# A change to a kernel

A Trainium2 kernel in Tile for eight cores. Each change is traced through the code before it is run; then its result is given, and at the end why.

## The inputs

From the reference program:

~~~python
kernel_name = 'mk_adj_ffn_d1_adj_r2_20ecc3'
~~~

The reference program's inputs, by name, type and shape, before any split over the cores:

~~~text
x: bfloat16 [128, 128, 128]
adj: bfloat16 [128, 128, 128]
L0_gnn_e_weight: bfloat16 [128, 128]
L0_gnn_Wx: bfloat16 [128, 128]
L0_gnn_Wh: bfloat16 [128, 128]
L0_gnn_b: bfloat16 [128]
L0_ffn_gate_w: bfloat16 [128, 16]
L0_ffn_gate_b: bfloat16 [16]
L0_ffn_w1: bfloat16 [16, 128, 256]
L0_ffn_b1: bfloat16 [16, 256]
L0_ffn_w2: bfloat16 [16, 256, 128]
L0_ffn_b2: bfloat16 [16, 128]
L0_ffn_gamma: bfloat16 [128]
L0_ffn_beta: bfloat16 [128]
~~~

## The kernel

This version passes the check below.

~~~python
import contextlib
from concourse import mybir, masks
import concourse.bass as bass
BF = mybir.dt.bfloat16
F32 = mybir.dt.float32
ALU = mybir.AluOpType
ACTF = mybir.ActivationFunctionType
ENG = mybir.EngineType
NB = 16
L = 128
D = 128
NE = 16
S = 8
NCH = L // S
SP_ = 32
NA = 10
NXP = 5
NSEM = 16
def input_shard_spec():
    cores = ("core_a", "core_b", "hbm")
    return {"x": (cores, None, None), "adj": (cores, None, None)}
def kernel(tc, ins, outs):
    nc = tc.nc
    x, adj = ins["x"], ins["adj"]
    out = outs[0]
    st = contextlib.ExitStack()
    with st:
        st.enter_context(tc.manual_schedule())
        cst = st.enter_context(tc.tile_pool(name="cst", bufs=1))
        wk = st.enter_context(tc.tile_pool(name="wk", bufs=3))
        big = st.enter_context(tc.tile_pool(name="big", bufs=3))
        hp = st.enter_context(tc.tile_pool(name="hp", bufs=5))
        dr = st.enter_context(tc.tile_pool(name="dr", bufs=3, space=bass.MemoryType.DRAM))
        ppx = st.enter_context(tc.tile_pool(name="ppx", bufs=2, space=bass.MemoryType.PSUM))
        ppz = st.enter_context(tc.tile_pool(name="ppz", bufs=3, space=bass.MemoryType.PSUM))
        ppo = st.enter_context(tc.tile_pool(name="ppo", bufs=2, space=bass.MemoryType.PSUM))
        ppt = st.enter_context(tc.tile_pool(name="ppt", bufs=1, space=bass.MemoryType.PSUM))
        x_l = cst.tile([128, NB, D], BF, name="x_l")
        g_l = cst.tile([128, NB, L], BF, name="g_l")
        ew = cst.tile([128, 128], BF, name="ew")
        wx = cst.tile([128, 128], BF, name="wx")
        wh = cst.tile([128, 128], BF, name="wh")
        bvec = cst.tile([128, 1], BF, name="bvec")
        gw = cst.tile([128, NE], BF, name="gw")
        b2 = cst.tile([128, D], BF, name="b2")
        gam = cst.tile([128, D], BF, name="gam")
        bet = cst.tile([128, D], BF, name="bet")
        gbt = cst.tile([128, NE], BF, name="gbt")
        w1 = cst.tile([128, NE, 256], BF, name="w1")
        w1a = cst.tile([128, NE, 256], BF, name="w1a")
        x_t = cst.tile([128, NCH, D], BF, name="x_t")
        w2 = cst.tile([128, NE, 2, D], BF, name="w2")
        def ld_x(c):
            def f():
                nc.sync.dma_start(out=x_t[:, c, :], in_=x[:, c * S:(c + 1) * S, :].rearrange("b t d -> b (t d)"))
            return f
        for q in range(4):
            bs = slice(q * 4, q * 4 + 4)
            nc.sync.dma_start(out=x_l[:, bs, :], in_=x[bs].rearrange("b l d -> l b d"))
            nc.sync.dma_start(out=g_l[:, bs, :], in_=adj[bs].rearrange("b l d -> l b d"))
        nc.scalar.dma_start(out=ew[:], in_=ins["L0_gnn_e_weight"][:, :])
        nc.scalar.dma_start(out=wx[:], in_=ins["L0_gnn_Wx"][:, :])
        warm = cst.tile([128, 1], F32, name="warm")
        nc.vector.memset(warm[:], 0.0)
        nc.scalar.activation(warm[:], warm[:], ACTF.Tanh)
        nc.sync.dma_start(out=wh[:], in_=ins["L0_gnn_Wh"][:, :])
        nc.sync.dma_start(out=bvec[:], in_=ins["L0_gnn_b"][:].rearrange("(p o) -> p o", o=1))
        nc.sync.dma_start(out=w1[:], in_=ins["L0_ffn_w1"].rearrange("e h f -> h e f"))
        nc.sync.dma_start(out=gw[:], in_=ins["L0_ffn_gate_w"][:, :])
        for c in range(4):
            ld_x(c)()
        nc.sync.dma_start(out=w1a[127:128, :, :], in_=ins["L0_ffn_b1"].rearrange("(o e) f -> o e f", o=1))
        nc.sync.dma_start(out=gbt[:], in_=ins["L0_ffn_gate_b"][:].partition_broadcast(128))
        nc.sync.dma_start(out=bet[:], in_=ins["L0_ffn_beta"][:].partition_broadcast(128))
        nc.sync.dma_start(out=w2[:], in_=ins["L0_ffn_w2"].rearrange("e (a p) h -> p e a h", p=128))
        nc.vector.memset(b2[:], 0.0)
        nc.sync.dma_start(out=b2[0:NE, :], in_=ins["L0_ffn_b2"][:, :])
        nc.sync.dma_start(out=gam[:], in_=ins["L0_ffn_gamma"][:].partition_broadcast(128))
        for c in range(4, 8):
            ld_x(c)()
        idf = cst.tile([128, 128], F32, name="idf")
        masks.make_identity(nc, idf[:])
        half = cst.tile([128, 4], F32, name="half")
        nc.gpsimd.memset(half[:], 0.5)
        nhalf = cst.tile([128, 1], F32, name="nhalf")
        nc.gpsimd.memset(nhalf[:], -0.5)
        h0 = cst.tile([128, NB], BF, name="h0")
        nc.vector.memset(h0[:], 0.0)
        ones = cst.tile([128, 512], BF, name="ones")
        nc.vector.memset(ones[:], 1.0)
        Gp = [cst.tile([128, 128], BF, name=f"Gp{i}") for i in range(2)]
        xa = [cst.tile([128, 128], BF, name=f"xa{i}") for i in range(2)]
        for i in range(2):
            nc.vector.memset(Gp[i][:], 0.0)
            nc.vector.memset(xa[i][:], 1.0)
        cmat = cst.tile([128, 128], BF, name="cmat")
        nc.vector.tensor_scalar(cmat[:], idf[:], 1.0 / 128, None, ALU.subtract)
        idb = cst.tile([128, 128], BF, name="idb")
        nc.vector.tensor_copy(idb[:], idf[:])
        amat = cst.tile([128, 128], BF, name="amat")
        nc.gpsimd.affine_select(out=amat[:], in_=idb[:], compare_op=ALU.is_ge, fill=-1.0, base=126,
                                pattern=[[0, 128]], channel_multiplier=-1)
        rmat = cst.tile([128, 128], BF, name="rmat")
        nc.vector.tensor_copy(rmat[:], idb[:])
        nc.vector.memset(rmat[:, 127:128], -1.0)
        nc.gpsimd.affine_select(out=rmat[:], in_=rmat[:], compare_op=ALU.is_ge, fill=0.0, base=126,
                                pattern=[[0, 128]], channel_multiplier=-1)
        bdiag = cst.tile([128, 128], BF, name="bdiag")
        igh = cst.tile([128, 128 + NE], BF, name="igh")
        nc.vector.tensor_copy(igh[:, 0:128], idf[:])
        gl = cst.tile([128, NE], BF, name="gl")
        W = cst.tile([128, 128], BF, name="W")
        xT = cst.tile([128, NCH, 128], BF, name="xT")
        P_sb = cst.tile([128, L, NB], BF, name="P_sb")
        def rsq(o, v):
            nc.gpsimd.tensor_scalar(o, v, 1e-5, None, ALU.add)
            nc.gpsimd.tensor_tensor(o, o, nhalf[:], ALU.pow)
        pst = {}
        def fuse_w():
            p_e = ppt.tile([128, 128], F32, name="pt", tag="pt")
            nc.tensor.matmul(p_e[:], lhsT=ew[:], rhs=cmat[:], start=True, stop=True)
            ewT = cst.tile([128, 128], BF, name="ewT")
            nc.scalar.copy(ewT[:], p_e[:])
            p_w = ppt.tile([128, 128], F32, name="pt", tag="pt")
            nc.tensor.matmul(p_w[:], lhsT=ewT[:], rhs=wx[:], start=True, stop=True)
            nc.scalar.copy(W[:], p_w[:])
        def prep_stats(q):
            mv = wk.tile([128, 4, 2], F32, name="mv", bufs=4)
            sums = wk.tile([128, 4], F32, name="sums", bufs=4)
            rs = wk.tile([128, 4], F32, name="rs", bufs=4)
            pst[q] = mv, sums, rs
            stt = wk.tile([128, 4, 6], F32, name="stt", bufs=4)
            for j in range(4):
                nc.vector.bn_stats(stt[:, j, :], x_l[:, q * 4 + j, :])
            for j in range(4):
                nc.vector.bn_aggr(mv[:, j, :], stt[:, j, :])
            nc.gpsimd.tensor_scalar(rs[:], mv[:, :, 1], 1e-5, None, ALU.add)
            nc.gpsimd.tensor_tensor(rs[:], rs[:], half[:], ALU.pow)
            for j in range(4):
                junk = wk.tile([128, L], BF, name="junk")
                nc.scalar.activation(junk[:], g_l[:, q * 4 + j, :], ACTF.Copy, accum_out=sums[:, j:j + 1])
        def prep_agg(q):
            bs = slice(q * 4, q * 4 + 4)
            mv, sums, rs = pst[q]
            ri = wk.tile([128, 4], F32, name="ri", bufs=4)
            nc.vector.scalar_tensor_tensor(ri[:], sums[:], 1e-7, rs[:], ALU.max, ALU.mult)
            rr = wk.tile([128, 4], F32, name="rr", bufs=4)
            nc.vector.reciprocal(rr[:], ri[:])
            pz = ppz.tile([128, 4, 128], F32, name="pz", tag="pz")
            xs = wk.tile([128, 4, D], BF, name="xs", bufs=4)
            nc.vector.tensor_tensor(xs[:], x_l[:, bs, :], rr[:].unsqueeze(2).to_broadcast([128, 4, D]), ALU.mult)
            for j in range(4):
                nc.tensor.matmul(pz[:, j, :], lhsT=xs[:, j, :], rhs=g_l[:, q * 4 + j, :], start=True, stop=True)
            if q < 3:
                nc.scalar.copy(P_sb[:, :, bs], pz[:].rearrange("p b m -> p m b"))
            else:
                nc.scalar.copy(P_sb[:, 0:SP_, bs], pz[:, :, 0:SP_].rearrange("p b m -> p m b"))
                nc.vector.tensor_copy(P_sb[:, SP_:, bs], pz[:, :, SP_:].rearrange("p b m -> p m b"))
        yT = {}
        psx = {}
        def scan_bias(k):
            def f():
                p = ppx.tile([128, SP_, NB], F32, name="px", tag="px")
                psx[k] = p
                nc.tensor.matmul(p[:], lhsT=bdiag[:], rhs=ones[:], start=True, stop=False, skip_group_check=True)
            return f
        def scan_pre(k, lo=0, hi=SP_):
            def f():
                nc.tensor.matmul(psx[k][:, lo:hi, :], lhsT=W[:], rhs=P_sb[:, k * SP_ + lo:k * SP_ + hi, :],
                                 start=False, stop=False, skip_group_check=True)
            return f
        prep_stats(0)
        prep_stats(1)
        fuse_w()
        prep_agg(0)
        prep_stats(2)
        prep_agg(1)
        prep_stats(3)
        nc.vector.tensor_scalar(bdiag[:], idf[:], bvec[:, 0:1], None, ALU.mult)
        scan_bias(0)()
        prep_agg(2)
        prep_agg(3)
        units, room, left = [], {}, {}
        LAT = {"PE": 210, "ACT": 185, "DVE": 190, "POOL": 130, "SP": 0}
        SAME = {"PE": 0, "ACT": 70, "DVE": 130, "POOL": 100, "SP": 0}
        COLD = 14000
        def add(name, eng, dur, prio, fn, deps=(), lat=None, make=(), use=()):
            units.append(dict(name=name, eng=eng, dur=dur, prio=prio, fn=fn, deps=list(deps),
                              lat=lat, make=list(make), use=list(use), idx=len(units)))
        HOLD = {"ACT": 80}
        def after(d, e, done):
            end, eng, lat = done[d]
            return end + (lat if lat is not None else SAME[eng] if e == eng else LAT[eng])
        def plan(free):
            done, where, pend = {}, {}, {e: [] for e in free}
            names = {u["name"] for u in units}
            avail = {p: [0] * n for p, n in room.items()}
            for u in units:
                assert all(d in names for d in u["deps"]), u
                pend[u["eng"]].append(u)
            for e in pend:
                pend[e].sort(key=lambda u: (u["prio"], u["idx"]))
            order = []
            while any(pend.values()):
                best = None
                for e, q in pend.items():
                    wait = None
                    for u in q[:240]:
                        if any(d not in done for d in u["deps"]):
                            continue
                        t = max([free[e]] + [after(d, e, done) for d in u["deps"]])
                        if any(not avail[p] for p, _, _ in u["make"]):
                            continue
                        t = max([t] + [min(avail[p]) for p, _, _ in u["make"]])
                        t = max(t, free[e])
                        if u["prio"] < 0 and wait is None:
                            wait = t
                        if e in HOLD and wait is not None and u["prio"] >= 0 and t < wait < t + u["dur"] - HOLD[e]:
                            continue
                        k = (t, u["prio"], u["idx"])
                        if best is None or k < best[0]:
                            best = (k, u)
                assert best is not None, "no unit can start"
                (t, _, _), u = best
                e = u["eng"]
                pend[e].remove(u)
                for p, inst, n in u["make"]:
                    avail[p].remove(min(avail[p]))
                    left[inst] = [n, p, 0]
                dur = u["dur"] * (1.7 if e == "PE" and t < COLD else 1)
                free[e] = t + dur
                done[u["name"]] = (t + dur, e, u["lat"])
                end = t + dur + LAT[e]
                for inst in u["use"]:
                    r = left[inst]
                    r[0] -= 1
                    r[2] = max(r[2], end)
                    if r[0] == 0:
                        avail[r[1]].append(r[2])
                order.append((t, len(order), u))
            order.sort(key=lambda o: o[:2])
            return order
        room.update(pz=3, pt=1, po=2, h=6, xs=3, wbc=5, px=1)
        left["px", 0] = [SP_, "px", 0]
        def aug_gate():
            p = ppt.tile([128, NE], F32, name="pt", tag="pt")
            nc.tensor.matmul(p[:], lhsT=cmat[:], rhs=gw[:], start=True, stop=True)
            nc.vector.tensor_copy(igh[:, 128:], p[:])
            nc.vector.tensor_tensor(gl[:], p[:], igh[:, 128:], ALU.subtract)
        env = {c: {} for c in range(NCH)}
        tmp = {}
        def aug_w1(e):
            def mm():
                tmp["aug", e] = ppz.tile([128, 256], F32, name="pz", tag="pz")
                nc.tensor.matmul(tmp["aug", e][:], lhsT=amat[:], rhs=w1[:, e, :], start=True, stop=True)
            def ev():
                nc.scalar.copy(w1a[0:127, e, :], tmp["aug", e][0:127, :])
            i = (e - NA) % NE
            add(("aug", e), "PE", 125, 200 + i * 500, mm, [("s", i)], make=[("pz", ("aug", e), 1)])
            add(("w1a", e), "ACT", 263, 500 + i * 500, ev, [("aug", e), ("y", i)], use=[("aug", e)])
        def tr_x(i):
            def mm():
                p = tmp["trx", i] = ppz.tile([128, 4, 128], BF, name="pz", tag="pz")
                for j in range(4):
                    nc.tensor.transpose(p[:, j, :], x_t[:, 4 * i + j, :], idb[:])
            def ev():
                nc.vector.tensor_copy(xT[:, 4 * i:4 * i + 4, :], tmp["trx", i][:])
            at = 9000 + 6000 * i if i else -100
            deps = [("ld", c) for c in range(4 * i, 4 * i + 4) if c >= 8] + ([("s", 18)] if i else [])
            add(("trx", i), "PE", 264, at, mm, deps, make=[("pz", ("trx", i), 1)])
            add(("xT", i), "DVE", 331, at, ev, [("trx", i)], use=[("trx", i)])
        def scan_units():
            for k in range(1, L // SP_):
                at = 454 * SP_ * k
                add(("sb", k), "PE", 263, at - 6000, scan_bias(k), make=[("px", ("px", k), SP_)])
                add(("sp", k), "PE", 263, at - 6000, scan_pre(k), [("sb", k)])
            def step(t):
                c, tl = divmod(t, S)
                def mm():
                    if tl == 0:
                        yT[c] = cst.tile([128, NB, S], BF, name=f"yT{c}")
                    pc, ptl = divmod(t - 1, S)
                    hprev = yT[pc][:, :, ptl] if t else h0[:]
                    nc.tensor.matmul(psx[t // SP_][:, t % SP_, :], lhsT=wh[:], rhs=hprev, start=False, stop=True,
                                     skip_group_check=True)
                def act():
                    nc.scalar.activation(yT[c][:, :, tl], psx[t // SP_][:, t % SP_, :], ACTF.Tanh)
                k = t // SP_
                add(("s", t), "PE", 25, -1000 + t, mm, ([("y", t - 1)] if t else []) + ([("sp", k)] if k else []))
                add(("y", t), "ACT", 64, -1000 + t, act, [("s", t)], use=[("px", k)])
            for t in range(L):
                step(t)
        ev = [dr.tile([8, 128, D], BF, name=f"ev{c}", bufs=1) for c in range(NCH)]
        osb = [cst.tile([128, D], BF, name=f"osb{c}") for c in range(NCH)]
        cc = st.enter_context(tc.collective(replica_groups=[list(range(8))],
                                            shared_outs=[e[:] for e in ev], sems=NSEM))
        def stage_a(c, at):
            e_ = env[c]
            def a0():
                p = ppt.tile([128, 128 + NE], F32, name="pt", tag="pt")
                yf = yT[c][:].rearrange("p b t -> p (b t)")
                pg = p[:, 128:]
                nc.tensor.matmul(p[:], lhsT=yf, rhs=igh[:], start=True, stop=False, skip_group_check=True)
                nc.tensor.matmul(pg, lhsT=yf, rhs=gl[:], start=False, stop=False, skip_group_check=True)
                nc.tensor.matmul(pg, lhsT=xT[:, c, :], rhs=igh[:, 128:], start=False, stop=False, skip_group_check=True)
                nc.tensor.matmul(pg, lhsT=xT[:, c, :], rhs=gl[:], start=False, stop=True, skip_group_check=True)
                e_["p"] = p
            def a1():
                x1 = e_["x1"] = wk.tile([128, D], F32, name="x1", bufs=5)
                nc.vector.tensor_tensor(x1[:], e_["p"][:, 0:128], x_t[:, c, :], ALU.add)
            def a1b():
                pg = e_["pg"] = wk.tile([128, NE], F32, name="pg", bufs=5)
                nc.scalar.copy(pg[:], e_["p"][:, 128:])
            def a2():
                stt = e_["st"] = wk.tile([128, 6], F32, name="st1", bufs=5)
                nc.vector.bn_stats(stt[:], e_["x1"][:])
            def a3():
                mv = e_["mv"] = wk.tile([128, 2], F32, name="mv1", bufs=5)
                nc.vector.bn_aggr(mv[:], e_["st"][:])
            def a4():
                r = e_["r"] = wk.tile([128, 1], F32, name="r1", bufs=5)
                rsq(r[:], e_["mv"][:, 1:2])
            def a4b():
                e_["x1b"] = wk.tile([128, D], F32, name="x1b", bufs=8)
                nc.gpsimd.tensor_tensor(e_["x1b"][:], e_["x1"][:], bet[:], ALU.add)
            def a5():
                lg = e_["lg"] = wk.tile([128, NE], F32, name="lg", bufs=5)
                nc.vector.scalar_tensor_tensor(lg[:], e_["pg"][:], e_["r"][:, 0:1], gbt[:], ALU.mult, ALU.add)
            def a6():
                mx = e_["mx"] = wk.tile([128, 8], F32, name="mx", bufs=5)
                nc.vector.max(mx[:], e_["lg"][:])
            def a7():
                nc.vector.tensor_scalar(xa[c % 2][:, 0:127], e_["x1"][:, 0:127], e_["mv"][:, 0:1], e_["r"][:, 0:1],
                                        ALU.subtract, ALU.mult)
            def a8():
                ctr = e_["ctr"] = wk.tile([128, 1], F32, name="ctr", bufs=5)
                mx = e_["mx"]
                nc.vector.tensor_scalar(ctr[:], mx[:, 0:1], mx[:, 1:2], -0.5, ALU.add, ALU.mult)
            def a9():
                msk = e_["msk"] = wk.tile([128, NE], F32, name="msk", bufs=5)
                nc.vector.tensor_scalar(msk[:], e_["lg"][:], e_["mx"][:, 1:2], 0.5, ALU.is_ge, ALU.mult)
            def a10():
                th = e_["th"] = wk.tile([128, NE], F32, name="th", bufs=5)
                nc.scalar.activation(th[:], e_["lg"][:], ACTF.Tanh, bias=e_["ctr"][:, 0:1])
            def a11():
                nc.vector.scalar_tensor_tensor(Gp[c % 2][:, 0:NE], e_["th"][:], 1.0, e_["msk"][:], ALU.add, ALU.mult)
            def a12():
                e_["p2"] = ppt.tile([128, 128], BF, name="pt", tag="pt")
                nc.tensor.transpose(e_["p2"][:], xa[c % 2][:], idb[:])
            def a13():
                e_["xaT"] = big.tile([128, 128], BF, name="xaT", bufs=8)
                nc.scalar.copy(e_["xaT"][:], e_["p2"][:])
            def a14():
                e_["p3"] = ppt.tile([128, 128], BF, name="pt", tag="pt")
                nc.tensor.transpose(e_["p3"][:], Gp[c % 2][:], idb[:])
            def a15():
                e_["GT"] = big.tile([128, 128], BF, name="GT", bufs=8)
                nc.vector.tensor_copy(e_["GT"][:], e_["p3"][:])
            def a16():
                e_["scr"] = dr.tile([NE, 128], BF, name="scr")
                nc.sync.dma_start(out=e_["scr"][:], in_=e_["GT"][0:NE, :])
            def a17():
                wbc = e_["wbc"] = big.tile([128, NE, 128], BF, name="wbc", bufs=5)
                nc.sync.dma_start(out=wbc[:].rearrange("p e t -> p (e t)"),
                                  in_=e_["scr"][:].rearrange("e t -> (e t)").partition_broadcast(128))
            def A(n, eng, dur, fn, deps, **kw):
                add((n, c), eng, dur, at, fn, [(d, c) for d in deps], **kw)
            add(("a0", c), "PE", 150, at, a0, [("y", c * S + S - 1), ("xT", c // 4)], make=[("pt", ("p", c), 2)])
            A("a1", "DVE", 202, a1, ["a0"], use=[("p", c)])
            A("a2", "DVE", 202, a2, ["a1"])
            A("a3", "DVE", 75, a3, ["a2"])
            A("a4", "POOL", 781, a4, ["a3"])
            A("a1b", "ACT", 64, a1b, ["a1"], use=[("p", c)])
            A("a5", "DVE", 146, a5, ["a4", "a1b"])
            A("a6", "DVE", 85, a6, ["a5"])
            add(("a7", c), "DVE", 256, at, a7, [("a4", c)] + ([("a12", c - 2)] if c > 1 else []))
            A("a8", "DVE", 130, a8, ["a6"])
            A("a9", "DVE", 138, a9, ["a6"])
            A("a10", "ACT", 200, a10, ["a8"])
            add(("a11", c), "DVE", 85, at, a11, [("a10", c), ("a9", c)] + ([("a14", c - 2)] if c > 1 else []))
            A("a14", "PE", 66, a14, ["a11"], make=[("pt", ("p3", c), 1)])
            A("a15", "DVE", 131, a15, ["a14"], use=[("p3", c)])
            A("a16", "SP", 600, a16, ["a15"], lat=1500)
            A("a17", "SP", 600, a17, ["a16"], lat=2700, make=[("wbc", ("wbc", c), 6)])
            A("a12", "PE", 66, a12, ["a7"], make=[("pt", ("p2", c), 1)])
            A("a13", "ACT", 158, a13, ["a12"], use=[("p2", c)])
            A("a4b", "POOL", 381, a4b, ["a1", "a4"])
        def XS(c, i):
            def f():
                if i == 0:
                    env[c]["xs"] = big.tile([128, NA, 128], BF, name="xse", bufs=3)
                en, a, b = ((nc.gpsimd, 0, 2), (nc.gpsimd, 2, NXP), (nc.vector, NXP, NA))[i]
                en.tensor_tensor(env[c]["xs"][:, a:b, :], env[c]["wbc"][:, a:b, :],
                                 env[c]["xaT"][:].unsqueeze(1).to_broadcast([128, b - a, 128]), ALU.mult)
            return f
        ga = []
        for i in range(0, NA, 2):
            ga.append(("A", [(i, 0), (i, 1), (i + 1, 0), (i + 1, 1)]))
        d0 = NA
        gd = [("D", [(d0 + k, 0) for k in range(4)]), ("D", [(d0 + k, 1) for k in range(4)]),
              ("D", [(d0 + 4, 0), (d0 + 5, 0), (d0 + 4, 1), (d0 + 5, 1)])]
        groups = [gd[0], ga[0], gd[1], ga[1], ga[2], gd[2], ga[3], ga[4]]
        def Z(c, g, k):
            def f():
                kind, blk = groups[g]
                e_ = env[c]
                if k == 0:
                    e_["pz", g] = ppz.tile([128, 4, 128], F32, name="pz", tag="pz")
                for j in (2 * k, 2 * k + 1):
                    e, f_ = blk[j]
                    rhs = e_["xaT"][:] if kind == "D" else e_["xs"][:, e, :]
                    nc.tensor.matmul(e_["pz", g][:, j, :], lhsT=w1a[:, e, f_ * 128:(f_ + 1) * 128], rhs=rhs,
                                     start=True, stop=True)
            return f
        def RELU(c, g, k):
            def f():
                kind, blk = groups[g]
                e_ = env[c]
                if k == 0:
                    e_["h", g] = hp.tile([128, 4, 128], BF, name="h", bufs=6)
                pz, h = e_["pz", g], e_["h", g]
                e0 = blk[0][0]
                if kind == "A":
                    nc.scalar.activation(h[:, 2 * k:2 * k + 2, :], pz[:, 2 * k:2 * k + 2, :], ACTF.Relu)
                elif g == 5:
                    nc.vector.scalar_tensor_tensor(h[:, 2 * k:2 * k + 2, :], pz[:, 2 * k:2 * k + 2, :], 0.0,
                                                   e_["wbc"][:, e0:e0 + 2, :], ALU.max, ALU.mult)
                else:
                    nc.vector.scalar_tensor_tensor(h[:], pz[:], 0.0, e_["wbc"][:, e0:e0 + 4, :], ALU.max, ALU.mult)
            return f
        def M2(c, g, k):
            def f():
                kind, blk = groups[g]
                e_ = env[c]
                if g == 0 and k == 0:
                    e_["po"] = ppo.tile([128, D], F32, name="po")
                po = e_["po"][:]
                if g == 0 and k == 0:
                    nc.tensor.matmul(po, lhsT=e_["GT"][:], rhs=b2[:], start=True, stop=False, skip_group_check=True)
                    nc.tensor.matmul(po, lhsT=e_["xaT"][:], rhs=rmat[:], start=False, stop=False,
                                     skip_group_check=True)
                h = e_["h", g]
                for j in (2 * k, 2 * k + 1):
                    e, f_ = blk[j]
                    nc.tensor.matmul(po, lhsT=h[:, j, :], rhs=w2[:, e, f_, :],
                                     start=False, stop=(g == 7 and j == 3), skip_group_check=True)
            return f
        def stage_f(c, at):
            for i, (eng, dur) in enumerate((("POOL", 590), ("POOL", 866), ("DVE", 402))):
                add(("xs", i, c), eng, dur, at - 1500, XS(c, i),
                    [("a17", c), ("a13", c)] + ([("xs", 0, c)] if i else []),
                    make=[] if i else [("xs", ("xs", c), 5)], use=[("wbc", c)])
            for g, (kind, blk) in enumerate(groups):
                slot = at + 625 * g
                es = sorted({e for e, _ in blk})
                deps = [("w1a", e) for e in es] if c == 0 else []
                if kind == "A":
                    deps += [("xs", 0 if e < 2 else 1 if e < NXP else 2, c) for e in es]
                for k in range(2):
                    add(("z", g, k, c), "PE", 132, slot + 312 * k, Z(c, g, k), [("a13", c)] + deps +
                        ([("z", g, 0, c)] if k else []), make=[] if k else [("pz", ("pz", g, c), 2)],
                        use=[("xs", c)] if kind == "A" and k else [])
                one = kind == "D" and g != 5
                for k in range(1 if one else 2):
                    add(("re", g, k, c), "ACT" if kind == "A" else "DVE",
                        264 if kind == "A" else 602 if one else 335, slot + 640 + 262 * k, RELU(c, g, k),
                        [("z", g, 1, c)] + ([("a17", c)] if kind == "D" else []) + ([("re", g, 0, c)] if k else []),
                        make=[] if k else [("h", ("h", g, c), 2)],
                        use=([("pz", g, c)] * (2 if one else 1)) + ([("wbc", c)] if kind == "D" and (one or k) else []))
                for k in range(2):
                    add(("m2", g, k, c), "PE", 132 if g or k else 264, slot + 2030 + 312 * k, M2(c, g, k),
                        [("re", g, 0 if one else 1, c)] + ([("a15", c)] if g == 0 else []) +
                        ([("m2", g, 0, c)] if k else [("m2", g - 1, 1, c)] if g else []),
                        make=[("po", ("po", c), 1)] if g == 0 and k == 0 else [], use=[("h", g, c)])
        def stage_o(c, at):
            e_ = env[c]
            def l0():
                e_["y2"] = wk.tile([128, D], F32, name="y2")
                nc.scalar.copy(e_["y2"][:], e_["po"][:])
            def l1():
                e_["st2"] = wk.tile([128, 6], F32, name="st2")
                nc.vector.bn_stats(e_["st2"][:], e_["y2"][:])
            def l2():
                e_["mv2"] = wk.tile([128, 2], F32, name="mv2")
                nc.vector.bn_aggr(e_["mv2"][:], e_["st2"][:])
            def l3():
                e_["r2"] = wk.tile([128, 1], F32, name="r2")
                rsq(e_["r2"][:], e_["mv2"][:, 1:2])
            def l4():
                e_["o1"] = wk.tile([128, D], F32, name="o1")
                nc.vector.scalar_tensor_tensor(e_["o1"][:], e_["y2"][:], e_["mv2"][:, 0:1], gam[:],
                                               ALU.subtract, ALU.mult)
            def l5():
                nc.vector.scalar_tensor_tensor(osb[c][:], e_["o1"][:], e_["r2"][:, 0:1], e_["x1b"][:],
                                               ALU.mult, ALU.add)
            def send():
                inc = cc.remote_dma_broadcast_einops(ev[c][:], osb[c][:], remote_sem=cc.sems[c],
                                                     repeat="R p f -> S R p f")
                cc.wait_inc(cc.sems[c], inc, acquire=[ev[c][:]])
            def store():
                nc.sync.dma_start(out=out[:, c * S:(c + 1) * S, :].rearrange("n t d -> n (t d)"),
                                  in_=ev[c][:].rearrange("r (b t) d -> (r b) (t d)", t=S))
            add(("l0", c), "ACT", 158, at, l0, [("m2", 7, 1, c)], use=[("po", c)])
            add(("l1", c), "DVE", 202, at, l1, [("l0", c)])
            add(("l2", c), "DVE", 75, at, l2, [("l1", c)])
            add(("l3", c), "POOL", 781, at, l3, [("l2", c)])
            add(("l4", c), "DVE", 263, at, l4, [("l2", c)])
            add(("l5", c), "DVE", 263, at, l5, [("l3", c), ("l4", c), ("a4b", c)])
            add(("send", c), "POOL", 955, at, send, [("l5", c)] + ([("send", c - 1)] if c else []), lat=4500)
            add(("st", c), "SP", 600, at + 8000, store, [("send", c)] + ([("st", c - 1)] if c else []))
        scan_pre(0, 0, 8)()
        scan_pre(0, 8, SP_)()
        tr_x(0)
        aug_gate()
        for i in range(1, 4):
            tr_x(i)
        for c in range(8, NCH):
            add(("ld", c), "SP", 600, 11000 + 600 * (c - 8), ld_x(c), lat=2500)
        for e in range(NE):
            aug_w1(e)
        scan_units()
        for c in range(NCH):
            at = 13000 + 5000 * c
            stage_a(c, at - 13000)
            stage_f(c, at)
            stage_o(c, at + 7500)
        for _, _, u in plan({"PE": 0, "ACT": 200, "DVE": 600, "POOL": 0, "SP": 7500}):
            u["fn"]()
~~~

## The check

Each version is built for the chip and then run in the instruction-level simulator with its race detector on. The run must end, and the outputs must be finite and agree with the reference within bounds. A version can fail by a data race, a semaphore race, a deadlock, NaN or inf, wrong values, a read of memory that it has not written, or a refusal by the build. The simulator fills memory that was never written with NaN and refuses most reads of bytes that still belong to an earlier tile. Tile gives a tile its slot at its first write; tiles of one tag take their slots in the order in which the code first writes them, while other ready work may be reordered; a deadlock over slots is found when the kernel is built. The race detector takes semaphore waits and drains, with what follows from them, as order. Queue order serves between TensorE's matmuls and transposes, except in the row-tile case below; on another engine it does not order a compute instruction's write after an earlier compute instruction's read, whatever the distance. It also counts as data races, when nothing orders them, two engines on one PSUM bank and 32-partition quadrant, reads included; two matmuls from different row tiles of one tiling mode into one bank and quadrant; and two Pool instructions in which different Q7 cores both read or both write the same 16 partitions, the cores being counted from each operand's start partition. A wait on an engine's compute instruction covers its earlier compute instructions. Most reads of SBUF or PSUM bytes last written under another tensor's name are refused, padding included.

## Change 1, to the kernel above

~~~diff
--- before.py
+++ after.py
@@ -50,34 +50,33 @@
         w1a = cst.tile([128, NE, 256], BF, name="w1a")
         x_t = cst.tile([128, NCH, D], BF, name="x_t")
         w2 = cst.tile([128, NE, 2, D], BF, name="w2")
-        def ld_x(c):
-            def f():
+        def ld_x(a, b):
+            for c in range(a, b):
                 nc.sync.dma_start(out=x_t[:, c, :], in_=x[:, c * S:(c + 1) * S, :].rearrange("b t d -> b (t d)"))
-            return f
+        def pair(t, q):
+            return t[q * 4:q * 4 + 4].rearrange("(k b) (l r) d -> (b l) k (r d)", k=2, r=2)
         for q in range(4):
             bs = slice(q * 4, q * 4 + 4)
-            nc.sync.dma_start(out=x_l[:, bs, :], in_=x[bs].rearrange("b l d -> l b d"))
-            nc.sync.dma_start(out=g_l[:, bs, :], in_=adj[bs].rearrange("b l d -> l b d"))
-        nc.scalar.dma_start(out=ew[:], in_=ins["L0_gnn_e_weight"][:, :])
-        nc.scalar.dma_start(out=wx[:], in_=ins["L0_gnn_Wx"][:, :])
+            nc.sync.dma_start(out=x_l[:, bs, :].rearrange("p (k r) d -> p k (r d)", r=2), in_=pair(x, q))
+            nc.sync.dma_start(out=g_l[:, bs, :].rearrange("p (k r) d -> p k (r d)", r=2), in_=pair(adj, q))
         warm = cst.tile([128, 1], F32, name="warm")
         nc.vector.memset(warm[:], 0.0)
         nc.scalar.activation(warm[:], warm[:], ACTF.Tanh)
+        nc.sync.dma_start(out=ew[:], in_=ins["L0_gnn_e_weight"][:, :])
+        nc.sync.dma_start(out=wx[:], in_=ins["L0_gnn_Wx"][:, :])
+        nc.sync.dma_start(out=bvec[:], in_=ins["L0_gnn_b"][:].rearrange("(p o) -> p o", o=1))
         nc.sync.dma_start(out=wh[:], in_=ins["L0_gnn_Wh"][:, :])
-        nc.sync.dma_start(out=bvec[:], in_=ins["L0_gnn_b"][:].rearrange("(p o) -> p o", o=1))
+        ld_x(0, 4)
+        nc.sync.dma_start(out=gw[:], in_=ins["L0_ffn_gate_w"][:, :])
         nc.sync.dma_start(out=w1[:], in_=ins["L0_ffn_w1"].rearrange("e h f -> h e f"))
-        nc.sync.dma_start(out=gw[:], in_=ins["L0_ffn_gate_w"][:, :])
-        for c in range(4):
-            ld_x(c)()
         nc.sync.dma_start(out=w1a[127:128, :, :], in_=ins["L0_ffn_b1"].rearrange("(o e) f -> o e f", o=1))
         nc.sync.dma_start(out=gbt[:], in_=ins["L0_ffn_gate_b"][:].partition_broadcast(128))
         nc.sync.dma_start(out=bet[:], in_=ins["L0_ffn_beta"][:].partition_broadcast(128))
-        nc.sync.dma_start(out=w2[:], in_=ins["L0_ffn_w2"].rearrange("e (a p) h -> p e a h", p=128))
+        nc.sync.dma_start(out=w2[:], in_=ins["L0_ffn_w2"].rearrange("e (p a) h -> p e a h", a=2))
         nc.vector.memset(b2[:], 0.0)
         nc.sync.dma_start(out=b2[0:NE, :], in_=ins["L0_ffn_b2"][:, :])
         nc.sync.dma_start(out=gam[:], in_=ins["L0_ffn_gamma"][:].partition_broadcast(128))
-        for c in range(4, 8):
-            ld_x(c)()
+        ld_x(4, 8)
         idf = cst.tile([128, 128], F32, name="idf")
         masks.make_identity(nc, idf[:])
         half = cst.tile([128, 4], F32, name="half")
@@ -139,19 +138,35 @@
             for j in range(4):
                 junk = wk.tile([128, L], BF, name="junk")
                 nc.scalar.activation(junk[:], g_l[:, q * 4 + j, :], ACTF.Copy, accum_out=sums[:, j:j + 1])
-        def prep_agg(q):
+        def prep_scale(q):
             bs = slice(q * 4, q * 4 + 4)
             mv, sums, rs = pst[q]
             ri = wk.tile([128, 4], F32, name="ri", bufs=4)
             nc.vector.scalar_tensor_tensor(ri[:], sums[:], 1e-7, rs[:], ALU.max, ALU.mult)
             rr = wk.tile([128, 4], F32, name="rr", bufs=4)
             nc.vector.reciprocal(rr[:], ri[:])
+            xs = wk.tile([128, 4, D], BF, name="xs", bufs=4)
+            pst[q] = xs
+            def scale(en, a, b):
+                en.tensor_tensor(xs[:, a:b, :], x_l[:, q * 4 + a:q * 4 + b, :],
+                                 rr[:, a:b].unsqueeze(2).to_broadcast([128, b - a, D]), ALU.mult)
+            if q < 3:
+                scale(nc.vector, 0, 4)
+            else:
+                scale(nc.gpsimd, 2, 4)
+                scale(nc.vector, 0, 2)
+        def prep_agg(q):
+            bs = slice(q * 4, q * 4 + 4)
+            xs = pst[q]
             pz = ppz.tile([128, 4, 128], F32, name="pz", tag="pz")
-            xs = wk.tile([128, 4, D], BF, name="xs", bufs=4)
-            nc.vector.tensor_tensor(xs[:], x_l[:, bs, :], rr[:].unsqueeze(2).to_broadcast([128, 4, D]), ALU.mult)
-            for j in range(4):
-                nc.tensor.matmul(pz[:, j, :], lhsT=xs[:, j, :], rhs=g_l[:, q * 4 + j, :], start=True, stop=True)
-            if q < 3:
+            for k in range(2):
+                for h in range(2):
+                    ps = slice(64 * h, 64 * h + 64)
+                    for r in range(2):
+                        j = 2 * k + r
+                        nc.tensor.matmul(pz[:, 2 * k + h, :], lhsT=xs[ps, j, :], rhs=g_l[ps, q * 4 + j, :],
+                                         start=r == 0, stop=r == 1)
+            if q < 2:
                 nc.scalar.copy(P_sb[:, :, bs], pz[:].rearrange("p b m -> p m b"))
             else:
                 nc.scalar.copy(P_sb[:, 0:SP_, bs], pz[:, :, 0:SP_].rearrange("p b m -> p m b"))
@@ -169,16 +184,15 @@
                 nc.tensor.matmul(psx[k][:, lo:hi, :], lhsT=W[:], rhs=P_sb[:, k * SP_ + lo:k * SP_ + hi, :],
                                  start=False, stop=False, skip_group_check=True)
             return f
-        prep_stats(0)
-        prep_stats(1)
+        for q in range(4):
+            prep_stats(q)
         fuse_w()
-        prep_agg(0)
-        prep_stats(2)
-        prep_agg(1)
-        prep_stats(3)
+        for q in range(3):
+            prep_scale(q)
+            prep_agg(q)
+        prep_scale(3)
         nc.vector.tensor_scalar(bdiag[:], idf[:], bvec[:, 0:1], None, ALU.mult)
         scan_bias(0)()
-        prep_agg(2)
         prep_agg(3)
         units, room, left = [], {}, {}
         LAT = {"PE": 210, "ACT": 185, "DVE": 190, "POOL": 130, "SP": 0}
@@ -409,7 +423,7 @@
                 for j in (2 * k, 2 * k + 1):
                     e, f_ = blk[j]
                     rhs = e_["xaT"][:] if kind == "D" else e_["xs"][:, e, :]
-                    nc.tensor.matmul(e_["pz", g][:, j, :], lhsT=w1a[:, e, f_ * 128:(f_ + 1) * 128], rhs=rhs,
+                    nc.tensor.matmul(e_["pz", g][:, j, :], lhsT=w1a[:, e, f_::2], rhs=rhs,
                                      start=True, stop=True)
             return f
         def RELU(c, g, k):
@@ -515,7 +529,7 @@
         for i in range(1, 4):
             tr_x(i)
         for c in range(8, NCH):
-            add(("ld", c), "SP", 600, 11000 + 600 * (c - 8), ld_x(c), lat=2500)
+            add(("ld", c), "SP", 600, 11000 + 600 * (c - 8), (lambda c=c: ld_x(c, c + 1)), lat=2500)
         for e in range(NE):
             aug_w1(e)
         scan_units()
~~~

### Trace

1. Hunks in diff order.
 - `ld_x(a, b)` now issues its DMAs directly over a range.
 - `pair` changes the layout of `x_l` and `g_l` (128 partitions, 16 slots of 128).
 - The `ew` and `wx` loads move from the scalar queue to sync; `bvec`, `wh`, `gw`, `w1` are reordered.
 - `w2` goes from `(a p)` to `(p a)`.
 - `prep_agg` is split into `prep_scale` (tag `xs` in `wk`, part of q=3 on Pool) and `prep_agg` (tag `pz`, half-height matmuls). The evacuation is split for q=2 too.
 - The preparation order changes: all four `prep_stats` come first.
 - `Z` takes `w1a[:, e, f_::2]`.
 - The late `ld` units use a lambda.

2. Loads through `ld_x`. `ld_x(0, 4)` and `ld_x(4, 8)` issue c=0..7. The units for c=8..15 run `lambda c=c: ld_x(c, c + 1)`, where the default binds c at definition. All 16 chunks of `x_t` are written once, and `tr_x` for i=2,3 still depends on `("ld", c)`. This closes.

3. Layout of `pair`. `t[q*4:q*4+4]` is [4,128,128] with strides 16384, 128, 1. In `"(k b) (l r) d -> (b l) k (r d)"`, k=2 and r=2, so b=2 and l=64. The step of b is 16384, the step of l is 256, and 64 × 256 = 16384, so (b l) merges into one dimension of 128. The (r d) part is 256 contiguous elements. The destination view `"p (k r) d -> p k (r d)"` is [128, 2, 256], and its partition is dim 0. Hence partition p = 64b + l, slot 4q + 2k + r, holds x[4q+2k+b, 2l+r, :]. Shapes agree on both sides, and every byte of `x_l` and `g_l` is written, q=0 to 3.

4. Do the statistics still match their rows? `bn_stats` and the `accum_out` sums work on one partition and one slot at a time, so each is over one (batch, row) pair. `rr[:, j]` then scales that same partition and slot of `x_l`. The adjacency row in `g_l` has the identical mapping. This closes.

5. Contraction values in `prep_agg`. For k=0, h=0, the matmuls read partitions 0–63, slots j=0 and 1, which hold batch 4q+0, rows 2l and 2l+1. Together they are all 128 rows. For k=0, h=1, partitions 64–127 give batch 4q+1. For k=1, h=1 the batch is 4q+3. The output goes to `pz[:, 2 * k + h, :]`, matching the batch index in `P_sb`. Numerically the sum is right.

6. Accumulation bits. The start at r=0 clears the bits of the whole bank on all four quadrants. The order is (k0,h0,r0), (k0,h0,r1), (k0,h1,r0) and so on, so each group issues its r=1 matmul before the next start. The clear leaves data intact, so no partial sum is lost by flags.

7. Where does `pz` live, and which rows of the array do the matmuls use? `pz` is [128, 4, 128] fp32: 4 × 128 × 4 = 2048 bytes, exactly one bank. All eight matmuls of one `prep_agg` write that bank, each on 128 output partitions, hence on all four quadrants. With `ps = slice(64 * h, 64 * h + 64)`, operands start at partition 0 for h=0 and 64 for h=1. K is 64 in both, so these are two row tiles, (0,0) and (64,0), of one 64-row tiling mode.

8. Does something order row tile 0 before row tile 64 here? The sequence for q=0 is `xs[0:64, 0, :]`, `xs[0:64, 1, :]` into columns 0–127, then `xs[64:128, 0, :]`, `xs[64:128, 1, :]` into columns 128–255, then back to partitions 0–63 for k=1. Nothing but the four loop headers stands between them. All eight are TensorE instructions, so the only order is the queue's. The Trainium skill's PSUM page says that different row tiles may not access the same bank at the same time and that software has to synchronise them; two such TensorE writes were measured to raise the collision error. The stated check likewise excepts row tiles from TensorE queue order and counts two such matmuls into one bank and quadrant as a data race.

9. Could disjoint columns or a semaphore from Tile close it? The collision is by bank × quadrant, so different columns of the bank do not help. Tile orders TensorE instructions on one tensor by queue alone and leaves exactly this case to the author. No wait arises from operands either: `xs` and `g_l` are ready before the first matmul, and later ones wait on nothing newer than what the first waited for. For q=3, Pool writes `xs[:, 2:4]`, which could add a wait before k=1, but that wait is on Pool, not on the earlier matmul, and k=0 still has both tiles adjacent. The pairs for q=0, 1, 2 and 3 all stay unordered.

10. `w2` and `Z`. `"e (p a) h -> p e a h"` puts hidden unit 2p + a at partition p. `w1a[:, e, f_::2]` picks units f_, f_+2, …, 128 columns, last 254 + f_. Hidden unit order agrees on both sides. A stationary operand with a column step of 2 is legal.

11. Pool scaling for q=3. `nc.gpsimd.tensor_tensor` reads `x_l` and `rr` and writes `xs`, all SBUF, at slots 2–3, while DVE writes slots 0–1. `rr` comes from DVE and Tile adds that wait. Operands start at partition 0, so core ownership matches. No PSUM operand is involved.

12. Slots. `mv`, `sums`, `rs`, `stt`, `ri`, `rr`, `xs` have `bufs=4` for four q. `junk` has three, each released by its single activation. `pst[q]` is read in `prep_scale` before being replaced by `xs`, which `prep_agg` then reads. `pz` has three slots, and each tile is evacuated within its own `prep_agg`. No cycle appears. `bdiag` comes after the `bvec` load and before `scan_bias(0)`.

13. Weighing. Layout, flags, hidden order and slots are consistent, so wrong values, unwritten reads or a deadlock are not indicated, and no operand looks refusable by the build. The half-height matmuls put two row tiles into one bank on all quadrants with queue order alone, for every q and on every schedule. The forecast is a data race reported at the first `prep_agg`.

Verdict before the run: it fails with a data race (chance of passing: 6 in 100).

### Result

The version failed with a data race.

~~~text
concourse.bass_interp.WorkerRaceCondition: Worker process crashed during simulation: 1 (exit code 1), 2 (exit code 1), 3 (exit code 1), 4 (exit code 1), 5 (exit code 1), 6 (exit code 1), 7 (exit code 1), 8 (exit code 1)
Worker 1 raised bass_rust.PsumBankConflict: PSUM bank conflict (core 0): PE WRITE(pz_310) and the earlier PE WRITE(pz_310) both use PSUM bank 2, partitions 0-31, and nothing orders them: the earlier instruction is PE instruction #8 and engine PE is only synchronized with PE instructions through #2. PSUM collision: two Tensor Engine matmuls from different row tiles (stationary operands at SBUF partitions 0 and 64, tiling mode 64x128) write the same PSUM bank quadrant (partitions 0-127 and 0-127) without ordering. The PE array runs different row tiles of one tiling mode concurrently; on trn2 thi [cut]
Prior Instruction I-312 :  PE Matmult out=[dt.float32@pz_310_set:[[512, 128], [1, 128]]] in=[dt.bfloat16@g_l_123_set+128:[[2048, 64], [1, 128]], dt.bfloat16@xs_308_set+128:[[512, 64], [1, 128]]] start_tensor_calc=False stop_tensor_calc=True tile_size=(64, 128) tile_position=(0, 0) ldweights=False  layer=timed_kernel
Current Instruction I-313 :  PE Matmult out=[dt.float32@pz_310_set+128:[[512, 128], [1, 128]]] in=[dt.bfloat16@g_l_123_set+131072:[[2048, 64], [1, 128]], dt.bfloat16@xs_308_set+32768:[[512, 64], [1, 128]]] start_tensor_calc=True stop_tensor_calc=False tile_size=(64, 128) tile_position=(64, 0) ldweights=False  layer=timed_kernel
Prior Instruction Traceback:
File "kernel.py", line 192, in kernel
prep_agg(q)
File "kernel.py", line 167, in prep_agg
nc.tensor.matmul(pz[:, 2 * k + h, :], lhsT=xs[ps, j, :], rhs=g_l[ps, q * 4 + j, :],
~~~

## Trying a fix

Step 8 found this fault: I-312 at `tile_position=(0, 0)` and I-313 at `(64, 0)` both write `pz_310`, bank 2. PE, instruction #8 being earlier, is synchronized only through #2. Each `h` needs its own bank; that keeps the half-height matmuls. The cut part is not needed.

~~~diff
--- before.py
+++ after.py
@@ -157,7 +157,6 @@
                 scale(nc.vector, 0, 2)
         def prep_agg(q):
-            bs = slice(q * 4, q * 4 + 4)
             xs = pst[q]
-            pz = ppz.tile([128, 4, 128], F32, name="pz", tag="pz")
+            pzs = [ppz.tile([128, 2, 128], F32, name="pz", tag="pz") for _ in range(2)]
             for k in range(2):
                 for h in range(2):
@@ -165,11 +164,13 @@
                     for r in range(2):
                         j = 2 * k + r
-                        nc.tensor.matmul(pz[:, 2 * k + h, :], lhsT=xs[ps, j, :], rhs=g_l[ps, q * 4 + j, :],
+                        nc.tensor.matmul(pzs[h][:, k, :], lhsT=xs[ps, j, :], rhs=g_l[ps, q * 4 + j, :],
                                          start=r == 0, stop=r == 1)
-            if q < 2:
-                nc.scalar.copy(P_sb[:, :, bs], pz[:].rearrange("p b m -> p m b"))
-            else:
-                nc.scalar.copy(P_sb[:, 0:SP_, bs], pz[:, :, 0:SP_].rearrange("p b m -> p m b"))
-                nc.vector.tensor_copy(P_sb[:, SP_:, bs], pz[:, :, SP_:].rearrange("p b m -> p m b"))
+            for h, pz in enumerate(pzs):
+                bs = slice(q * 4 + h, q * 4 + 4, 2)
+                if q < 2:
+                    nc.scalar.copy(P_sb[:, :, bs], pz[:].rearrange("p b m -> p m b"))
+                else:
+                    nc.scalar.copy(P_sb[:, 0:SP_, bs], pz[:, :, 0:SP_].rearrange("p b m -> p m b"))
+                    nc.vector.tensor_copy(P_sb[:, SP_:, bs], pz[:, :, SP_:].rearrange("p b m -> p m b"))
         yT = {}
         psx = {}
~~~

Each live `pz` now sees one row tile. When a slot passes to the other row tile, its first matmul waits for the evacuation, which waited for the old matmuls. Two of three `ppz` slots are live per `prep_agg`; PSUM stays at 2 + 3 + 2 + 1 = 8 banks. Batches 4q + h and 4q + h + 2 land through the step of 2. The remaining risk is a hidden fault in the later, unrun part of the change. Chance of passing: 87 in 100.

The patched version passed the check.

The patched version passed, in the simulator and not on a chip. The patch cures the fault: each live `pz` bank now takes matmuls from one row tile, and the half-height contraction stays. It gives up slot depth and copy size: one `prep_agg` holds two of the three `ppz` slots, so the next one's second tile waits for an evacuation, and twice as many copies each move half as much. No other printed place needs the same mend.

## Why change 1 failed

The rule comes from the stated check and the Trainium skill's PSUM page: different row tiles of one tiling mode may not access one PSUM bank and quadrant at once, and software must order them. Before the change, `lhsT=xs[:, j, :]` took all 128 partitions, so every matmul ran on one row tile and queue order served.

The fault is real on a chip: the page reports the collision error at four or more fp32 columns per matmul, and these write 128.

The trace in hindsight. Steps 7 to 9 decided it, and apart from one count in step 8 they hold.

One small slip: step 8 counts four loop headers between the matmuls of q=0, but `prep_agg` has three, over k, h and r, beside the assignments of `ps` and `j`. None of them orders anything, so the conclusion stands. Step 9's remark that the Pool write for q=3 could add a wait is rightly set aside, since the failure already comes at the first change of h.

The patched version keeps the `pair` layout, the partition halves, the Pool scaling for q=3, the `(p a)` order of `w2` and `f_::2`. Its pass bears out steps 3, 10 and 11 in the simulator, as parts of one run and not each tested alone.

To carry over. When a matmul's contraction is cut into partition ranges that make different row tiles of one tiling mode, check that matmuls from different row tiles write different PSUM banks or different quadrants of a bank, or are ordered by a semaphore wait or an explicit drain; disjoint columns of one bank and quadrant and TensorE queue order do not suffice.
